# A change to a kernel

A Trainium2 kernel in Tile for eight cores. Each change is traced through the code before it is run; then its result is given, and at the end why.

## The inputs

From the reference program:

~~~python
kernel_name = 'mk_flamingo_gated_d2_seqx_r2_9564f7'
~~~

The reference program's inputs, by name, type and shape, before any split over the cores:

~~~text
x: bfloat16 [2, 1024, 512]
ctx_512: bfloat16 [2, 2048, 256]
g_xattn: bfloat16 [2]
g_ffn: bfloat16 [2]
L0_xattn_Wk: bfloat16 [512, 512]
L0_xattn_bk: bfloat16 [512]
L0_xattn_Wq: bfloat16 [512, 512]
L0_xattn_bq: bfloat16 [512]
L0_xattn_Wv: bfloat16 [512, 512]
L0_xattn_bv: bfloat16 [512]
L0_xattn_Wck: bfloat16 [256, 512]
L0_xattn_bck: bfloat16 [512]
L0_xattn_Wcq: bfloat16 [512, 512]
L0_xattn_bcq: bfloat16 [512]
L0_xattn_Wcv: bfloat16 [256, 512]
L0_xattn_bcv: bfloat16 [512]
L0_xattn_Wp: bfloat16 [512, 512]
L0_xattn_bp: bfloat16 [512]
L0_ffn_Ws: bfloat16 [512, 8]
L0_ffn_bs: bfloat16 [8]
L0_ffn_W1: bfloat16 [8, 512, 2048]
L0_ffn_b1: bfloat16 [8, 2048]
L0_ffn_W2: bfloat16 [8, 2048, 512]
L0_ffn_b2: bfloat16 [8, 512]
L1_xattn_Wq: bfloat16 [512, 512]
L1_xattn_bq: bfloat16 [512]
L1_xattn_Wk: bfloat16 [256, 512]
L1_xattn_bk: bfloat16 [512]
L1_xattn_Wv: bfloat16 [256, 512]
L1_xattn_bv: bfloat16 [512]
L1_xattn_Wo: bfloat16 [512, 512]
L1_xattn_bo: bfloat16 [512]
L1_ffn_Wr: bfloat16 [512, 8]
L1_ffn_W1: bfloat16 [8, 512, 2048]
L1_ffn_b1: bfloat16 [8, 2048]
L1_ffn_W2: bfloat16 [8, 2048, 512]
L1_ffn_b2: bfloat16 [8, 512]
~~~

## The kernel

This version passes the check below. Parts that the changes do not touch are left out, as marked.

~~~python
import concourse.bass as bass
from concourse import mybir
from concourse.kernels.custom_comms.mesh import tile_mesh_allgather_device, tile_mesh_alltoall_device
BF = mybir.dt.bfloat16
F32 = mybir.dt.float32
I32 = mybir.dt.int32
ACTF = mybir.ActivationFunctionType
OP = mybir.AluOpType
AX = mybir.AxisListType
RG = [list(range(8))]
ALL = ("core_a", "core_b", "hbm")
HG = ("core_b", "hbm")
SCALE = 1.0 / (32.0 ** 0.5)
EPS = 1e-5
PE, ACT = mybir.EngineType.PE, mybir.EngineType.Activation
NSUB = 32
NROUND = 5
BOUND = 1e18
def input_shard_spec():
    spec = {"x": ("core_a", None, None), "ctx_512": ("core_a", None, None)}
    for n in ("Wk", "Wq", "Wv", "Wck", "Wcq", "Wcv"):
        spec["L0_xattn_" + n] = (None, HG)
    for n in ("bk", "bq", "bv", "bck", "bcq", "bcv"):
        spec["L0_xattn_" + n] = (HG,)
    for l in ("L0", "L1"):
        spec[l + "_ffn_W1"] = (ALL, None, None)
        spec[l + "_ffn_W2"] = (ALL, None, None)
        spec[l + "_ffn_b1"] = (ALL, None)
        spec[l + "_ffn_b2"] = (ALL, None)
    return spec
class K:
    pass
def kernel(tc, ins, outs):
# ... lines 34 to 37 left out
    with tc.sbuf_pool(name="perm", bufs=1) as perm, tc.psum_pool(name="ps", bufs=1) as ps, order:
        s.perm, s.ps, s.out = perm, ps, outs[0]
        s.res = perm.tile([128, 2, 512], F32, name="res")
        with tc.sbuf_pool(name="kv1", bufs=1) as kv1:
            s.kv1 = kv1
            s.k1T = kv1.tile([128, 4, 2048], BF, name="k1T")
            s.v1 = kv1.tile([128, 16, 512], BF, name="v1")
            s.spare = []
            with tc.sbuf_pool(name="a0", bufs=1) as a0:
                attn0(s, a0)
            with tc.sbuf_pool(name="m0", bufs=1) as m0:
                moe(s, m0, 0, 256, ACTF.Gelu_apprx_tanh)
            with tc.sbuf_pool(name="a1", bufs=1) as a1:
                attn1(s, a1)
        with tc.sbuf_pool(name="m1", bufs=1) as m1:
            moe(s, m1, 1, 512, ACTF.Gelu)
def bank(s, n):
    if n % 4 < 2:
        return psum(s, "S", [128, 2, 512], bufs=2)[:, 0, :]
    return psum(s, "YD"[n % 4 - 2], [128, 512])[:]
def idle_work(s, n):
    for _ in range(min(n, len(s.spare))):
        s.spare.pop(0)()
def keep_warm(s, n):
    if n:
        t = psum(s, "Y", [128, 512])
    for _ in range(n):
        s.nc.tensor.matmul(t[:], lhsT=s.ones[:, 0:128], rhs=s.ones[:], start=True, stop=True)
def psum(s, tag, shape, dt=F32, bufs=1):
    return s.ps.tile(shape, dt, name=tag, tag=tag, bufs=bufs)
def band(s, name, dt, fill, op, keep, dims=(128,), step=1):
    nc = s.nc
    t = s.perm.tile([128, *dims], dt, name=name)
    nc.gpsimd.memset(t[:], keep)
    pat = [[step, dims[0]]] + [[0, d] for d in dims[1:]]
    nc.gpsimd.affine_select(out=t[:], in_=t[:], compare_op=op, fill=fill, base=0, pattern=pat, channel_multiplier=-1)
    return t
URGENT = ("L0_xattn_bq", "L0_xattn_bk", "L0_xattn_bcq", "L0_xattn_bck", "L0_xattn_bv", "L0_xattn_bcv")
LATER = ("L0_xattn_bp", "L1_xattn_bo", "L1_xattn_bq", "L1_xattn_bk", "L1_xattn_bv", "L0_ffn_b1", "L1_ffn_b1")
def bias_rows(s, names, eng, nm):
    rows = s.perm.tile([56, 128], BF, name="brows" + nm)
    at = {}
    r = 0
    for n in names:
        a = s.ins[n]
        a = a[0] if "b1" in n else a[:]
        c = a.shape[0] // 128
        eng.dma_start(out=rows[r : r + c, :], in_=a.rearrange("(n p) -> n p", p=128))
        at[n] = r
        r += c
    return rows, r, at
def bias_cols(s, rows, r, at, nm):
    pb = psum(s, "m", [128, 64], BF, bufs=2)
    s.nc.tensor.transpose(pb[:, 0:r], rows[0:r, :], s.ident[0:r, 0:r])
    t = s.perm.tile([128, 56], F32, name="bT" + nm)
    s.nc.vector.tensor_copy(t[:, 0:r], pb[:, 0:r])
    for n in at:
        s.bcol[n] = (t, at[n])
def consts(s):
    nc, perm = s.nc, s.perm
    s.bcol = {}
    s.ones = perm.tile([128, 512], BF, name="ones")
    nc.vector.memset(s.ones[:], 1.0)
    s.zero = perm.tile([1, 512], BF, name="zero")
    nc.vector.memset(s.zero[:], 0.0)
    s.ones_f = perm.tile([128, 128], F32, name="ones_f")
    nc.vector.memset(s.ones_f[:], 1.0)
    s.nhalf = perm.tile([128, 8], F32, name="nhalf")
    nc.vector.memset(s.nhalf[:], -0.5)
    s.dstep = perm.tile([128, NSUB - 1], F32, name="dstep")
    nc.vector.memset(s.dstep[:], -32.0)
    for lo, hi, d in ((1, 3, 2.0**-9), (3, 4, 2.0**-8), (5, 6, 2.0**-7), (9, 10, 2.0**-6), (17, 18, 2.0**-5)):
        nc.vector.memset(s.dstep[:, lo - 1 : hi - 1], -32.0 * (1.0 - d))
    s.ident = band(s, "ident", BF, 0.0, OP.is_equal, 1.0)
    s.causal = band(s, "causal", BF, 0.0, OP.is_ge, 3.0e38)
def small_loads(s):
    nc, perm, ins = s.nc, s.perm, s.ins
    s.late = bias_rows(s, LATER, nc.sync, "1")
    g = perm.tile([1, 4], BF, name="gates")
    nc.sync.dma_start(out=g[0:1, 0:2], in_=ins["g_xattn"][:].unsqueeze(0))
    nc.sync.dma_start(out=g[0:1, 2:4], in_=ins["g_ffn"][:].unsqueeze(0))
    s.g = g
    s.row = {}
    for n in ("L0_xattn_bp", "L1_xattn_bo", "L0_ffn_b2", "L1_ffn_b2", "L0_ffn_bs"):
        a = ins[n]
        d = a.shape[-1]
        t = perm.tile([1, d], BF, name="row_" + n)
        nc.sync.dma_start(out=t[:], in_=a[:] if len(a.shape) == 2 else a[:].unsqueeze(0))
        s.row[n] = t
def consts_late(s):
    nc, perm, ins = s.nc, s.perm, s.ins
    s.causalT = band(s, "causalT", BF, 3.0e38, OP.is_gt, -3.0e38)
    s.upper = band(s, "upper", BF, 0.0, OP.is_gt, 1.0)
    s.pick = band(s, "pick", BF, 0.0, OP.is_equal, 1.0, (16, 128))
    s.iota = perm.tile([128, 512], BF, name="iota")
    nc.gpsimd.iota(s.iota[:], pattern=[[1, 512]], base=-256, channel_multiplier=0, allow_small_or_imprecise_dtypes=True)
    s.kidx = perm.tile([128, 4], F32, name="kidx")
    nc.gpsimd.iota(s.kidx[:], pattern=[[128, 4]], base=-256, channel_multiplier=1, allow_small_or_imprecise_dtypes=True)
    s.cidx = perm.tile([128, NSUB - 1, 16], BF, name="cidx")
    nc.gpsimd.iota(s.cidx[:], pattern=[[1, NSUB - 1], [0, 16]], base=1, channel_multiplier=0, allow_small_or_imprecise_dtypes=True)
def gates(s):
    nc, perm = s.nc, s.perm
    gt = perm.tile([1, 4], F32, name="gt")
    nc.scalar.activation(gt[:], s.g[:], ACTF.Tanh)
    pg = psum(s, "m", [128, 4], F32, bufs=2)
    nc.tensor.matmul(pg[:], lhsT=s.ones_f[0:1, :], rhs=gt[:], start=True, stop=True)
    s.gate = perm.tile([128, 4], F32, name="gate")
    nc.vector.tensor_copy(s.gate[:], pg[:])
def bias(s, n, i=0):
    t, c = s.bcol[n]
    return t[:, c + i : c + i + 1]
def load_w(s, pool, n, kc, m, eng=None, tag=None):
    t = pool.tile([128, kc, m], BF, name="w_" + n, tag=tag or "w_" + n)
    a = s.ins[n]
    a = a[0] if len(a.shape) == 3 else a[:]
    (eng or s.nc.sync).dma_start(out=t[:], in_=a.rearrange("(c p) m -> p c m", p=128))
    return t
def ln_coef(s, pool, x, n, nm):
    nc = s.nc
    st = pool.tile([128, n, 6], F32, name="st" + nm)
    mv = pool.tile([128, n, 2], F32, name="mv" + nm)
    ve = pool.tile([128, n], F32, name="ve" + nm)
    rs = pool.tile([128, n], F32, name="rs" + nm)
# ... lines 161 to 167 left out
def ln_stat(s, pool, i, nm):
    if i == 0:
        s.st = pool.tile([128, 2, 6], F32, name="st" + nm)
        s.mv = pool.tile([128, 2, 2], F32, name="mv" + nm)
        s.ve = pool.tile([128, 2], F32, name="ve" + nm)
        s.rs = pool.tile([128, 2], F32, name="rs" + nm)
    s.nc.vector.bn_stats(s.st[:, i, :], s.res[:, i, :])
    s.nc.vector.bn_aggr(s.mv[:, i, :], s.st[:, i, :])
    s.nc.vector.tensor_scalar_add(s.ve[:, i : i + 1], s.mv[:, i, 1:2], EPS)
    s.nc.gpsimd.tensor_tensor(s.rs[:, i : i + 1], s.ve[:, i : i + 1], s.nhalf[:, 0:1], OP.pow)
def router_weights(s, l, pool):
    nc = s.nc
    w, bn, ws = ((s.wp, "L0_xattn_bp", s.ws[0]), (s.wo1, "L1_xattn_bo", s.ws[1]))[l]
    wT = s.kv1.tile([128, 4, 512], BF, name=f"wT{l}", tag="wT")
    hl = s.perm.tile([128, 2, 4, 8], BF, name=f"hl{l}")
    k = s.perm.tile([128, 24], F32, name=f"rk{l}")
    s.router[l] = (hl, k)
    def turn(jp):
        t = psum(s, "m", [128, 2, 512], BF, bufs=2)
        for jj in range(2):
            for c in range(4):
                nc.tensor.transpose(t[:, jj, 128 * c : 128 * c + 128], w[:, c, 256 * jp + 128 * jj : 256 * jp + 128 * jj + 128], s.ident[:])
        (nc.scalar.copy if l else nc.vector.tensor_copy)(wT[:, 2 * jp : 2 * jp + 2, :], t[:])
    def mult():
        t = psum(s, "m", [128, 64], bufs=2)
        for c in range(4):
            for j in range(4):
                nc.tensor.matmul(t[:, 8 * c : 8 * c + 8], lhsT=wT[:, j, 128 * c : 128 * c + 128], rhs=ws[:, j, :], start=j == 0, stop=j == 3)
        bb = pool.tile([128, 4, 128], BF, name=f"bb{l}")
        bt, bc = s.bcol[bn]
        nc.vector.tensor_copy(bb[:], bt[:, bc : bc + 4].unsqueeze(2).broadcast_to([128, 4, 128]))
        for j in range(4):
            nc.tensor.matmul(t[:, 32:40], lhsT=s.ones[:, 0:128], rhs=ws[:, j, :], start=j == 0, stop=j == 3)
        for j in range(4):
            nc.tensor.matmul(t[:, 40:48], lhsT=bb[:, j, :], rhs=ws[:, j, :], start=j == 0, stop=j == 3)
        nc.tensor.matmul(t[:, 48:56], lhsT=s.ones[0:1, 0:128], rhs=s.row["L0_ffn_bs"][:], start=True, stop=True)
        nc.vector.tensor_copy(k[:], t[:, 32:56])
        hi = hl[:, 0, :, :].rearrange("p c e -> p (c e)")
        nc.vector.tensor_copy(hi, t[:, 0:32])
        nc.vector.tensor_tensor(hl[:, 1, :, :].rearrange("p c e -> p (c e)"), t[:, 0:32], hi, OP.subtract)
    return [lambda: turn(0), lambda: turn(1), mult]
def router_old(s, l, pool, parts):
    nc = s.nc
    xT = [pool.tile([128, 4, 256], BF, name=f"roT{l}{u}") for u in range(len(parts))]
    def turn(u):
        t = psum(s, "m", [128, 4, 256], BF, bufs=2)
        for i in range(2):
            for c in range(4):
                nc.tensor.transpose(t[:, c, 128 * i : 128 * i + 128], parts[u][:, i, 128 * c : 128 * c + 128], s.ident[:])
        nc.vector.tensor_copy(xT[u][:], t[:])
    def mult():
        t = psum(s, "m", [128, 2, 8], bufs=2)
        n = 4 * len(parts)
        for i in range(2):
            for q in range(n):
                nc.tensor.matmul(t[:, i, :], lhsT=xT[q // 4][:, q % 4, 128 * i : 128 * i + 128], rhs=s.ws[l][:, q % 4, :], start=q == 0, stop=q == n - 1)
        s.old = s.perm.tile([128, 2, 8], F32, name=f"old{l}")
        k = s.router[l][1]
        nc.vector.scalar_tensor_tensor(s.old[:], k[:, 8:16].unsqueeze(1).broadcast_to([128, 2, 8]), s.gate[:, l : l + 1], t[:], OP.mult, OP.add)
    return [lambda u=u: turn(u) for u in range(len(parts))] + [mult]
def router_raw(s, l, yT):
    nc = s.nc
    hl = s.router[l][0]
    t = psum(s, "m", [128, 2, 8], bufs=2)
    for i in range(2):
        for q in range(8):
            nc.tensor.matmul(t[:, i, :], lhsT=yT[:, q % 4, 128 * i : 128 * i + 128], rhs=hl[:, q // 4, q % 4, :], start=q == 0, stop=q == 7)
    s.raw = s.perm.tile([128, 2, 8], F32, name="raw")
    nc.vector.scalar_tensor_tensor(s.raw[:], t[:], s.gate[:, l : l + 1], s.old[:], OP.mult, OP.add)
def inverse(s, pool, d, nm, chk, then=None):
    nc = s.nc
    dT = pool.tile([128, 16, 32], F32, name="dT" + nm)
    nc.vector.transpose(dT[:].rearrange("p a b -> p (a b)"), d)
    r = pool.tile([128, 16], F32, name="rT" + nm)
    nc.vector.reciprocal(r[:], dT[:, :, 0])
    jk = pool.tile([128, 16], F32, name="jk" + nm)
    nc.vector.scalar_tensor_tensor(jk[:], dT[:, :, 0], 1.0, r[:], OP.mult, OP.max, accum_out=chk)
    if then is not None:
        then()
    rb = pool.tile([128, 16, 32], F32, name="rB" + nm)
    nc.vector.tensor_copy(rb[:], r[:].unsqueeze(2).broadcast_to([128, 16, 32]))
    rc = pool.tile([128, 512], F32, name="rc" + nm)
    nc.vector.transpose(rc[:], rb[:].rearrange("p a b -> p (a b)"))
    return rc
def guard_flag(s, P, chk, n):
    nc = s.nc
    jk = P.tile([128, n], F32, name="okj")
    ok = P.tile([128, 1], F32, name="ok")
    nc.vector.tensor_scalar(jk[:], chk[:], BOUND, 0.0, OP.is_le, OP.add, accum_out=ok[:])
    t = psum(s, "m", [128, 8], bufs=2)
    nc.tensor.matmul(t[0:1, 0:1], lhsT=ok[:], rhs=s.ones_f[:, 0:1], start=True, stop=True)
    flag = P.tile([1, 1], I32, name="flag")
    nc.vector.tensor_scalar(flag[:], t[0:1, 0:1], 128.0 * n - 0.5, None, OP.is_lt)
    return flag
def guard(s, flag, body):
    keep_warm(s, 6)
    v = s.nc.values_load(flag[0:1, 0:1])
    with s.tc.If(v > 0, preferred_fallthrough_block=False):
        with s.tc.sbuf_pool(name="ex", bufs=1) as X:
            body(X)
def exact(s, P, srcs, outs, bcol):
    nc = s.nc
    hm = P.tile([128, 4], F32, name="xhm")
    hn = P.tile([128, 4], F32, name="xhn")
# ... lines 272 to 275 left out
    tbl = P.tile([128, 17], BF, name="xtbl")
    nc.vector.memset(tbl[:, 0:8], 3.0e38)
    nc.vector.memset(tbl[:, 8:17], -3.0e38)
    with s.tc.For_i(0, 32) as u:
        h, blk = u % 4, u // 4
        hs = P.tile([128, 2], F32, name="xhs")
        nc.vector.tensor_copy(hs[:, 0:1], hm[:, bass.ds(h, 1)])
        nc.vector.tensor_copy(hs[:, 1:2], hn[:, bass.ds(h, 1)])
        bt = P.tile([128, 1], F32, name="xbt")
        nc.vector.tensor_copy(bt[:], bcol(blk))
        yq = P.tile([128, 128], F32, name="xyq")
        for n, (qq, kk, vv, keys, diag) in enumerate(srcs):
            qm = P.tile([128, 128], BF, name="xqm")
            nc.vector.tensor_scalar(qm[:], qq[:, bass.ds(blk * 128, 128)], hs[:, 0:1], None, OP.mult)
            kk, vv = kk(blk), vv(blk)
            if diag:
                hl = P.tile([128, 2, 8], BF, name="xhl")
                nc.vector.tensor_copy(hl[:, 0, :], tbl[:, bass.ds(7 - blk, 8)])
                nc.vector.tensor_copy(hl[:, 1, :], tbl[:, bass.ds(8 - blk, 8)])
                mask = P.tile([128, 8, 128], BF, name="xmask")
                nc.vector.tensor_tensor(mask[:], s.causalT[:].unsqueeze(1).broadcast_to([128, 8, 128]), hl[:, 0, :].unsqueeze(2).broadcast_to([128, 8, 128]), OP.min)
                nc.vector.tensor_tensor(mask[:], mask[:], hl[:, 1, :].unsqueeze(2).broadcast_to([128, 8, 128]), OP.max)
            mx = P.tile([128, 2], F32, name="xmx")
            S = []
            for c in range(keys // 1024):
                t = psum(s, "S", [128, 2, 512], bufs=2)
                for b in range(2):
                    nc.tensor.matmul(t[:, b, :], lhsT=qm[:], rhs=kk[:, 1024 * c + 512 * b : 1024 * c + 512 * b + 512], start=True, stop=True)
                t = t[:].rearrange("p a b -> p (a b)")
                if diag:
                    nc.vector.tensor_tensor(t, t, mask[:].rearrange("p a b -> p (a b)"), OP.min)
                nc.vector.tensor_reduce(mx[:, c : c + 1], t, AX.X, OP.max)
                S.append(t)
            nm = P.tile([128, 1], F32, name="xnm")
            nc.vector.tensor_reduce(nm[:], mx[:, 0 : len(S)], AX.X, OP.max)
            nc.vector.tensor_scalar(nm[:], nm[:], -SCALE, None, OP.mult)
            p = P.tile([128, 2048], BF, name="xp")
            sm = P.tile([128, 2], F32, name="xsm")
            for c, t in enumerate(S):
                nc.scalar.activation(p[:, 1024 * c : 1024 * c + 1024], t, ACTF.Exp, scale=SCALE, bias=nm[:], accum_out=sm[:, c : c + 1])
            ri = P.tile([128, 1], F32, name="xri")
            nc.vector.tensor_reduce(ri[:], sm[:, 0 : len(S)], AX.X, OP.add)
            nc.vector.reciprocal(ri[:], ri[:])
            pT = P.tile([128, 8, 128], BF, name="xpT")
            y = psum(s, "Y", [128, 512])
            nt = keys // 128
            for k0 in range(0, nt, 8):
# ... lines 323 to 326 left out
                for j in range(8):
                    nc.tensor.matmul(y[:, 0:128], lhsT=pT[:, j, :], rhs=vv[:, k0 + j, :], start=k0 + j == 0, stop=k0 + j == nt - 1)
            if n == 0:
                nc.vector.tensor_scalar(yq[:], y[:, 0:128], ri[:], None, OP.mult)
            else:
                nc.vector.scalar_tensor_tensor(yq[:], y[:, 0:128], ri[:], yq[:], OP.mult, OP.add)
        yb = P.tile([128, 128], BF, name="xyb")
# ... lines 334 to 336 left out
        mine = P.tile([128, 128], F32, name="xyq")
        nc.vector.tensor_scalar(mine[:], t[:], bt[:], hs[:, 0:1], OP.add, OP.mult)
        for o, base in outs:
            old = P.tile([128, 128], F32, name="xold")
            nc.vector.tensor_scalar(old[:], o[:, bass.ds(blk * 128 + base, 128)], hs[:, 1:2], None, OP.mult)
            nc.vector.tensor_tensor(o[:, bass.ds(blk * 128 + base, 128)], old[:], mine[:], OP.add)
def attn0(s, P):
    nc, tc, ins = s.nc, s.tc, s.ins
    x = P.tile([128, 8, 512], BF, name="x")
    xr = ins["x"][0].rearrange("(n p) d -> p n d", p=128)
    ctx = P.tile([128, 16, 256], BF, name="ctx", tag="ctx")
    cr = ins["ctx_512"][0].rearrange("(n p) d -> p n d", p=128)
    def lx(h):
        nc.sync.dma_start(out=x[:, 2 * h : 2 * h + 2, :], in_=xr[:, 2 * h : 2 * h + 2, :])
    def lc(h):
        nc.sync.dma_start(out=ctx[:, 8 * h : 8 * h + 8, :], in_=cr[:, 8 * h : 8 * h + 8, :])
# ... lines 353 to 361 left out
    warm = P.tile([128, 8], F32, name="warm")
    nc.scalar.activation(warm[:], s.nhalf[:], ACTF.Exp)
    keep_warm(s, 16)
    wk = load_w(s, P, "L0_xattn_Wk", 4, 128)
    wq = load_w(s, P, "L0_xattn_Wq", 4, 128)
    wv = load_w(s, P, "L0_xattn_Wv", 4, 128)
    lx(2)
    lx(3)
    s.wk1 = load_w(s, s.kv1, "L1_xattn_Wk", 2, 512)
    s.wv1 = load_w(s, s.kv1, "L1_xattn_Wv", 2, 512)
    s.wp = load_w(s, s.perm, "L0_xattn_Wp", 4, 512)
    s.wq1 = load_w(s, s.perm, "L1_xattn_Wq", 4, 512)
# ... lines 374 to 377 left out
    xnT = P.tile([128, 4, 1024], BF, name="xnT")
    qT = P.tile([128, 1024], BF, name="qT")
    kT = P.tile([128, 1024], BF, name="kT")
    cqT = P.tile([128, 1024], BF, name="cqT")
    v = P.tile([128, 8, 128], BF, name="v")
    ctxT = s.ctxT = s.kv1.tile([128, 2, 2048], BF, name="ctxT")
    kcT = P.tile([128, 2048], BF, name="kcT")
    vc = P.tile([128, 16, 128], BF, name="vc")
    xns = {}
    def norm(h):
        xn = xns[h] = P.tile([128, 4, 512], BF, name="xn", tag="xn")
        for u in range(2):
            n0 = 4 * h + 2 * u
            mv, rs = ln_coef(s, P, x[:, n0 : n0 + 2, :], 2, f"a{h}{u}")
            for i in range(2):
                nc.vector.tensor_scalar(xn[:, 2 * u + i, :], x[:, n0 + i, :], mv[:, i, 0:1], rs[:, i : i + 1], OP.subtract, OP.mult)
    def xT(h, cp):
        t = psum(s, "m", [128, 2, 512], BF, bufs=2)
        for i in range(4):
            for cc in range(2):
                c = 2 * cp + cc
                nc.tensor.transpose(t[:, cc, 128 * i : 128 * i + 128], xns[h][:, i, 128 * c : 128 * c + 128], s.ident[:])
        if cp and h == 0:
            nc.vector.tensor_copy(xnT[:, 2, 0:512], t[:, 0, :])
            nc.scalar.copy(xnT[:, 3, 0:512], t[:, 1, :])
        else:
            nc.vector.tensor_copy(xnT[:, 2 * cp : 2 * cp + 2, 512 * h : 512 * h + 512], t[:])
    def halves(mult, done):
        t = []
        def first():
            t.append(psum(s, "m", [128, 512], bufs=2))
            mult(t[0], 0)
        def second():
            mult(t[0], 1)
            done(t[0])
        return [first, second]
    def proj(h, w, b, dst, eng="v"):
        def mult(t, u):
            for c in (2 * u, 2 * u + 1):
                nc.tensor.matmul(t[:], lhsT=w[:, c, :], rhs=xnT[:, c, 512 * h : 512 * h + 512], start=c == 0, stop=c == 3)
        def done(t):
            nc.vector.tensor_scalar_add(dst[:, 512 * h : 512 * h + 512], t[:], bias(s, b))
        return halves(mult, done)
    def projv(h):
        def mult(t, u):
            for i in (2 * u, 2 * u + 1):
                for c in range(4):
                    nc.tensor.matmul(t[:, 128 * i : 128 * i + 128], lhsT=xnT[:, c, 512 * h + 128 * i : 512 * h + 128 * i + 128], rhs=wv[:, c, :], start=c == 0, stop=c == 3)
        def done(t):
            nc.vector.tensor_copy(v[:, 4 * h : 4 * h + 4, :].rearrange("p i d -> p (i d)"), t[:])
        return halves(mult, done)
    def cT(g):
        t = psum(s, "m", [128, 2, 512], BF, bufs=2)
        for c in range(2):
            for i in range(4):
                nc.tensor.transpose(t[:, c, 128 * i : 128 * i + 128], ctx[:, 4 * g + i, 128 * c : 128 * c + 128], s.ident[:])
        (nc.scalar.copy if g < 1 else nc.vector.tensor_copy)(ctxT[:, :, 512 * g : 512 * g + 512], t[:])
    def ck(g):
        t = psum(s, "m", [128, 512], bufs=2)
        for c in range(2):
            nc.tensor.matmul(t[:], lhsT=wck[:, c, :], rhs=ctxT[:, c, 512 * g : 512 * g + 512], start=c == 0, stop=c == 1)
        if g < 1:
            nc.scalar.activation(kcT[:, 512 * g : 512 * g + 512], t[:], ACTF.Identity, bias=bias(s, "L0_xattn_bck"))
        else:
            nc.vector.tensor_scalar_add(kcT[:, 512 * g : 512 * g + 512], t[:], bias(s, "L0_xattn_bck"))
    def cv(g):
        t = psum(s, "m", [128, 4, 128], bufs=2)
        for i in range(4):
            for c in range(2):
                nc.tensor.matmul(t[:, i, :], lhsT=ctxT[:, c, 512 * g + 128 * i : 512 * g + 128 * i + 128], rhs=wcv[:, c, :], start=c == 0, stop=c == 1)
        (nc.scalar.copy if g < 1 else nc.vector.tensor_copy)(vc[:, 4 * g : 4 * g + 4, :], t[:])
    pid = nc.vector.partition_id()
    xo = P.tile([128, 2, 512], BF, name="xo")
    s.router = {}
    Q = ("L0_xattn_bq", qT)
    KK = ("L0_xattn_bk", kT)
    CQ = ("L0_xattn_bcq", cqT)
# ... lines 455 to 464 left out
    def own_tokens():
        nc.vector.tensor_copy(xo[:], x[:, bass.ds((pid % 4) * 2, 2), :])
        nc.gpsimd.tensor_copy(s.res[:], xo[:])
    fill = []
    def more(n, fs):
        fill.extend([("", f) for f in fs[:-1]] + [(n, fs[-1])])
    for g in (1, 2, 3):
        more(f"ck{g}", [lambda g=g: cT(g), lambda g=g: ck(g)])
        more(f"cv{g}", [lambda g=g: cv(g)])
        if g == 2:
            more("n1", [lambda: norm(1)])
    more("", [lambda: xT(1, 0), lambda: xT(1, 1)])
    more("cq1", proj(1, wcq, *CQ))
    more("k0", proj(0, wk, *KK))
    more("q0", proj(0, wq, *Q))
    more("v0", projv(0))
    more("k1", proj(1, wk, *KK))
    more("q1", proj(1, wq, *Q))
    more("v1", projv(1))
    more("", [lambda: (own_tokens(), bias_cols(s, *s.late, "1")), lambda: gates(s)] + router_weights(s, 0, P) + router_old(s, 0, P, [xo]))
    s.spare = kv1_pieces(s)
    for _ in range(10):
        more("", s.spare.pop(0)("m", nc.vector))
    done = {"cq0"}
    done |= {"ck0", "cv0"}
    def pop():
        if fill:
            n, f = fill.pop(0)
            f()
            done.add(n)
    def need(n):
        while n not in done:
            pop()
    bvs = P.tile([128, 1], F32, name="bvs")
    nc.vector.tensor_add(bvs[:], bias(s, "L0_xattn_bv"), bias(s, "L0_xattn_bcv"))
    ydup = P.tile([128, 8, 256], BF, name="ydup", tag="xn")
    chk = P.tile([128, 4], F32, name="chk")
    ysb = P.tile([128, 2, 512], F32, name="ysb")
    steps = []
    for qc, kind in ((0, 1), (1, 1), (0, 0), (1, 0)):
        n = 16 if kind else 4 * qc + 4
        for kt in range(n):
            off = 0 if kind else max(0, kt * 128 - qc * 512)
            for hp in range(2):
                steps.append((qc, kind, kt, hp, off, kt == 0, kt == n - 1))
    pairs = len(steps) // 2
    acc = {}
    def last_sums():
        w = router_weights(s, 1, s.kv1)
        s.late_kv = s.spare[19:]
        kv = [(lambda f=f: [g() for g in f("S", nc.scalar)]) for f in s.spare[:19]]
        s.spare = w[0:2] + kv[0:2] + w[2:3] + kv[2:]
        idle_work(s, 4)
        s.flag = guard_flag(s, P, chk, 4)
    def finish_job(qc, kind):
        y, d = acc.pop((qc, kind))
        c = 2 * qc + kind
        yc = P.tile([128, 512], F32, name="yc")
        e = nc.vector if c == 2 else nc.gpsimd
        (nc.scalar.copy if c == 2 else nc.vector.tensor_copy)(yc[:], y[:])
        rc = inverse(s, P, d[:], "0", chk[:, c : c + 1], last_sums if c == 2 else None)
        if kind:
            e.tensor_tensor(ysb[:, qc, :], yc[:], rc[:], OP.mult)
            e.tensor_tensor(ysb[:, qc, :], ysb[:, qc, :], bvs[:].broadcast_to([128, 512]), OP.add)
        else:
            e.tensor_tensor(yc[:], yc[:], rc[:], OP.mult)
            o = [ydup[:, u + 2 * qc : u + 2 * qc + 2, :].rearrange("p j t -> p (j t)") for u in (0, 4)]
            e.tensor_tensor(o[0], yc[:], ysb[:, qc, :], OP.add)
            e.tensor_copy(o[1], o[0])
    with tc.sbuf_pool(name="pp", bufs=6) as PP:
        live = {}
        def score(i):
            qc, kind, kt, hp, off, first, last = steps[i]
            if kind == 0:
                need("k%d" % qc)
                need("q%d" % qc)
                kk, qq = kT, qT
            else:
                need("cq%d" % qc)
                need("ck%d" % (kt // 4))
                kk, qq = kcT, cqT
            S = psum(s, "S", [128, 2, 512], bufs=2)
            p = PP.tile([128, 2, 512], BF, name="p")
            for hh in range(2):
                r = 32 * (2 * hp + hh)
                nc.tensor.matmul(S[:, hh, off:512], lhsT=kk[r : r + 32, 128 * kt : 128 * kt + 128],
                                 rhs=qq[r : r + 32, 512 * qc + off : 512 * qc + 512], start=True, stop=True, tile_position=(r, 0))
            nc.scalar.activation(p[:, :, off:512], S[:, :, off:512], ACTF.Exp, scale=SCALE)
            if kind == 0 and 128 * kt >= 512 * qc:
                nc.vector.tensor_tensor(p[:, :, off : off + 128], p[:, :, off : off + 128],
                                        s.causal[:].unsqueeze(1).broadcast_to([128, 2, 128]), OP.min)
            live[i] = p
        def values(j):
            qc, kind, kt, _, off, first, last = steps[2 * j]
            if kind == 0:
                need("v%d" % qc)
                vv = v
            else:
                need("cv%d" % (kt // 4))
                vv = vc
            if (qc, kind) not in acc:
                acc[qc, kind] = (psum(s, "Y", [128, 512]), psum(s, "D", [128, 512]))
            y, d = acc[qc, kind]
            ph = [live[2 * j], live[2 * j + 1]]
            for h in range(4):
                r = 32 * h
                nc.tensor.matmul(y[r : r + 32, off:512], lhsT=vv[:, kt, r : r + 32], rhs=ph[h // 2][:, h % 2, off:512], start=first, stop=last, tile_position=(0, r))
            for h in range(4):
                r = 32 * h
                nc.tensor.matmul(d[r : r + 32, off:512], lhsT=s.ones[:, 0:32], rhs=ph[h // 2][:, h % 2, off:512], start=first, stop=last, tile_position=(0, r))
            if last:
                finish_job(qc, kind)
        for j in range(pairs + 2):
            if j < pairs:
                score(2 * j)
                score(2 * j + 1)
            if j > 1:
                values(j - 2)
            pop()
            if j > 28 and j % 2:
                pop()
            if j == pairs - 1:
                while fill:
                    pop()
    def redo(X):
        yflat = ydup[:].rearrange("p j t -> p (j t)")
        exact(s, X, [(qT, lambda b: kT, lambda b: v, 1024, True), (cqT, lambda b: kcT, lambda b: vc, 2048, False)],
              [(yflat, 0), (yflat, 1024)], lambda b: bvs[:])
    guard(s, s.flag, redo)
    recv = P.tile([128, 8, 256], BF, name="yrecv", tag="ctx")
    tile_mesh_alltoall_device(tc, recv[:], ydup[:], replica_groups=RG)
    own = P.tile([128, 4, 256], BF, name="yown")
    idle_work(s, 4)
    keep_warm(s, 6)
    nc.vector.tensor_copy(own[:], recv[:, bass.ds((pid // 4) * 4, 4), :])
    proj_res(s, own, s.wp, "L0_xattn_bp", 0)
def proj_res(s, yT, w, b, l):
    nc = s.nc
    for i in range(2):
        t = psum(s, "m", [128, 512], bufs=2)
        nc.tensor.matmul(t[:], lhsT=s.ones[0:1, 0:128], rhs=s.row[b][:], start=True, stop=False)
        for c in range(4):
            nc.tensor.matmul(t[:], lhsT=yT[:, c, 128 * i : 128 * i + 128], rhs=w[:, c, :], start=False, stop=c == 3)
        nc.vector.scalar_tensor_tensor(s.res[:, i, :], t[:], s.gate[:, l : l + 1], s.res[:, i, :], OP.mult, OP.add)
        ln_stat(s, s.perm, i, f"m{l}")
    router_raw(s, l, yT)
    if l == 0:
        idle_work(s, 4)
    keep_warm(s, 12)
def load_ffn(s, l, after=None):
    s.ffn = []
    for n, kc, m in (("W1", 4, 2048), ("W2", 16, 512)):
        t = s.perm.tile([128, kc, m], BF, name=f"w_L{l}_{n}", tag="ffn" + n)
        if after is not None:
            s.nc.vector.tensor_copy(t[0:1, 0, 0:1], after)
        s.nc.sync.dma_start(out=t[:], in_=s.ins[f"L{l}_ffn_{n}"][0].rearrange("(c p) m -> p c m", p=128))
        s.ffn.append(t)
def moe(s, P, l, k, gelu):
    nc, tc = s.nc, s.tc
# ... lines 624 to 627 left out
    ng = P.tile([128, 2, 8], F32, name="ng")
    nl = P.tile([128, 2, 8], F32, name="nl")
# ... lines 630 to 636 left out
    mn = P.tile([128, 2], F32, name="mn")
    nc.vector.tensor_reduce(mn[:], nl[:], AX.X, OP.min)
    le = P.tile([128, 2, 8], F32, name="le")
    sm = P.tile([128, 2], F32, name="sm")
    for i in range(2):
        nc.scalar.activation(le[:, i, :], nl[:, i, :], ACTF.Exp, scale=-1.0, bias=mn[:, i : i + 1], accum_out=sm[:, i : i + 1])
    dummy = P.tile([128, 8], F32, name="dummy")
    nc.vector.reciprocal(sm[:], sm[:])
    pr = P.tile([128, 8, 2], F32, name="pr")
    nc.vector.tensor_tensor(pr[:].rearrange("p e i -> p i e"), le[:], sm[:].unsqueeze(2).broadcast_to([128, 2, 8]), OP.mult)
    pv = P.tile([128, 8, 2], F32, name="pv")
    tile_mesh_alltoall_device(tc, pv[:], pr[:], replica_groups=RG)
    xb = P.tile([128, 2, 512], BF, name="xb")
    nb = P.tile([128, 2], F32, name="nb")
    nc.gpsimd.tensor_tensor(nb[:], mv[:, :, 0], rs[:], OP.mult)
    nc.gpsimd.tensor_scalar(nb[:], nb[:], -1.0, None, OP.mult)
    for i in range(2):
        nc.scalar.activation(xb[:, i, :], res[:, i, :], ACTF.Identity, bias=nb[:, i : i + 1], scale=rs[:, i : i + 1])
    xall = P.tile([128, 8, 1024], BF, name="xall")
    tile_mesh_allgather_device(tc, xall[:], xb[:].rearrange("p i d -> p (i d)"), "R p f -> S p R f", replica_groups=RG)
    pv2 = pv[:].rearrange("p r i -> p (r i)")
    pbc, parts = spread(s, P, "p", pr[:].rearrange("p e i -> p (e i)"), nc.scalar.copy)
    nt = NSUB - 1
    w = P.tile([128, 16], F32, name="w0")
    ub = P.tile([128, 16], BF, name="ub0")
    nc.vector.tensor_scalar(ub[:], pv2, float(NSUB), None, OP.mult)
    nc.vector.tensor_scalar(w[:], pv2, float(NSUB), None, OP.mult)
    for rnd in range(NROUND):
        ge = P.tile([128, nt, 16], BF, name="ge", bufs=2)
        nc.vector.tensor_tensor(ge[:], ub[:].unsqueeze(1).broadcast_to([128, nt, 16]), s.cidx[:], OP.is_ge)
        cnt = psum(s, "m", [128, nt], bufs=2)
        for j in range(16):
            nc.tensor.matmul(cnt[:], lhsT=s.ones[:, 0:128], rhs=ge[:, :, j], start=j == 0, stop=j == 15)
        parts.pop(0)()
        idle_work(s, 1)
        keep_warm(s, 2 * l)
        if rnd == 3:
            nc.scalar.activation(dummy[:], le[:, 0, :], gelu)
        w32 = P.tile([128, 16], F32, name="w32", bufs=2)
        nc.vector.tensor_scalar(w32[:], w[:], float(NSUB), None, OP.mult)
        num = P.tile([128, 1], F32, name="num", bufs=2)
        jk = P.tile([128, nt], F32, name="jkc", bufs=2)
        nc.vector.scalar_tensor_tensor(jk[:], cnt[:], float(k), s.dstep[:], OP.is_ge, OP.mult, accum_out=num[:])
        if rnd < NROUND - 1:
            ub = P.tile([128, 16], BF, name="ub", bufs=2)
            nc.vector.tensor_scalar(ub[:], w32[:], num[:], None, OP.add)
        w = P.tile([128, 16], F32, name="w", bufs=2)
        nc.vector.tensor_scalar(w[:], w32[:], num[:], None, OP.add)
    sel = P.tile([128, 16], BF, name="sel")
    nc.vector.tensor_scalar(sel[:], w[:], 0.0, None, OP.is_ge)
    cum = P.tile([128, 16], F32, name="cum")
    nc.vector.tensor_tensor_scan(cum[:], s.ones_f[:, 0:16], sel[:], 0.0, OP.mult, OP.add)
    exc = P.tile([128, 16], BF, name="exc")
    nc.vector.tensor_tensor(exc[:], cum[:], sel[:], OP.subtract)
    if l:
        pw = psum(s, "m", [128, 16], bufs=2)
        nc.tensor.matmul(pw[:], lhsT=s.ones[:, 0:128], rhs=exc[:], start=True, stop=True)
        wi = P.tile([1, 16], I32, name="wi")
        nc.vector.tensor_scalar(wi[:], pw[0:1, :], float(k - 128), None, OP.min)
    pp = psum(s, "m", [128, 16], bufs=2)
    nc.tensor.matmul(pp[:], lhsT=s.upper[:], rhs=sel[:], start=True, stop=False)
    nc.tensor.matmul(pp[:], lhsT=s.ones[:, 0:128], rhs=exc[:], start=False, stop=True)
    far = P.tile([128, 16], F32, name="far")
    nc.vector.tensor_scalar(far[:], sel[:], -8192.0, 8192.0 - 256.0, OP.mult, OP.add)
    ni = 4 if l else 2
    pos = P.tile([128, 8, ni], F32, name="pos")
    pos2 = P.tile([128, 16], F32, name="pos2")
    nc.vector.tensor_tensor(pos2[:], pp[:], far[:], OP.add)
    nc.gpsimd.tensor_copy(pos[:, :, 0:2], pos2[:].rearrange("p (r i) -> p r i", i=2))
    if l:
        nc.scalar.copy(pos[:, :, 2:4], pw[:].rearrange("p (r i) -> p r i", i=2))
    posw = P.tile([128, 8, ni], F32, name="posw")
    tile_mesh_alltoall_device(tc, posw[:], pos[:], replica_groups=RG)
    if l:
        kt0 = P.tile([128, 8, 2], F32, name="kt0")
        nc.vector.tensor_scalar(kt0[:], posw[:, :, 2:4], 128.0, None, OP.is_ge)
        nc.vector.scalar_tensor_tensor(kt0[:], posw[:, :, 2:4], 256.0, kt0[:], OP.is_ge, OP.add)
        slot = P.tile([128, 8, 2], F32, name="slot")
        nc.vector.scalar_tensor_tensor(slot[:], kt0[:], -128.0, posw[:, :, 0:2], OP.mult, OP.add)
        ri = P.tile([1, 16], I32, name="ri")
# ... lines 717 to 720 left out
    oh = P.tile([128, 16, n], BF, name="oh")
    at = pos2[:]
    if l:
        rel = P.tile([128, 16], F32, name="rel")
        nc.vector.tensor_scalar(rel[:], pw[:], float(k - 128), None, OP.min)
        nc.vector.tensor_tensor(rel[:], pos2[:], rel[:], OP.subtract)
        at = rel[:]
# ... lines 728 to 731 left out
    if l:
        for c in range(4):
            nc.tensor.matmul(g[c][:, 0:k], lhsT=s.ones[0:1, 0:128], rhs=s.zero[:], start=True, stop=False, skip_group_check=True)
        _, v = nc.values_load_multi_w_load_instructions(wi[0:1, :], engines=(PE,), min_val=0, max_val=k - 128,
                                                        skip_runtime_bounds_check_because="a prefix count, cut at the maximum")
        where = [bass.ds(v[t], 128) for t in range(16)]
    for cs in ((0,), (1,), (2,), (3,)) if l else ((0, 1), (2, 3)):
        for t in range(16):
            for c in cs:
                nc.tensor.matmul(g[c][:, where[t]], lhsT=xall[:, t // 2, 512 * (t % 2) + 128 * c : 512 * (t % 2) + 128 * c + 128],
                                 rhs=oh[:, t, :], start=l == 0 and t == 0, stop=t == 15, skip_group_check=l == 1)
    xsT = P.tile([128, 4, k], BF, name="xsT")
    for c in range(4):
        (nc.scalar.copy if c % 2 else nc.vector.tensor_copy)(xsT[:, c, :], g[c][:, 0:k])
    w1, w2 = s.ffn
    hT = P.tile([128, 16, k], BF, name="hT")
    cw = P.tile([128, 2, 2048], BF, name="cw")
    for f in range(16):
# ... lines 750 to 753 left out
        if f == 1:
            posb, parts = spread(s, P, "q", posw2, nc.vector.tensor_copy)
        if f % 2 and parts:
            parts.pop(0)()
        if f == 11:
            for kt in range(2):
# ... lines 760 to 762 left out
    def second(kt, t, c0, c1):
        nc.tensor.matmul(t, lhsT=s.ones[0:1, 0:128], rhs=b2[:, c0:c1], start=True, stop=False)
        for f in range(16):
            nc.tensor.matmul(t, lhsT=hT[:, f, 128 * kt : 128 * kt + 128], rhs=w2[:, f, c0:c1], start=False, stop=f == 15)
    def send(dst, t, nm, stream):
        eo = P.tile([128, t.shape[-1]], BF, name="eo" + nm, bufs=2)
        nc.scalar.copy(eo[:], t)
        tile_mesh_allgather_device(tc, dst, eo[:], "R p f -> S p R f", replica_groups=RG, stream=stream)
    if l == 0:
        rcv = [P.tile([128, 8, 512], BF, name=f"rcv{kt}") for kt in range(2)]
        for kt in range(2):
            t = psum(s, "YD"[kt], [128, 512])
            second(kt, t[:], 0, 512)
            send(rcv[kt][:], t[:], "", "ab"[kt])
        nc.scalar.activation(dummy[:], hT[:, 15, 0:8], ACTF.Exp)
        acc = [bank(s, 2 * i) for i in range(2)]
        for kt in range(2):
            for i in range(2):
                for e in range(8):
                    nc.tensor.matmul(acc[i], lhsT=cw[:, kt, 256 * e + 128 * i : 256 * e + 128 * i + 128], rhs=rcv[kt][:, e, :],
                                     start=kt == 0 and e == 0, stop=kt == 1 and e == 7)
        for i in range(2):
            nc.vector.scalar_tensor_tensor(res[:, i, :], acc[i], gate, res[:, i, :], OP.mult, OP.add)
            ln_stat(s, s.perm, i, "b")
        return
    rcv = [P.tile([128, 4, 8, 256], BF, name=f"rcv{h}") for h in range(2)]
    for kt in range(4):
        if kt == 2:
            _, first = nc.values_load_multi_w_load_instructions(ri[0:1, :], engines=(PE,), min_val=0, max_val=4096,
                                                                skip_runtime_bounds_check_because="one of 0, 2048 and 4096")
        if kt < 3:
            t = psum(s, "D" if kt % 2 else "Y", [128, 512])
# ... lines 795 to 802 left out
    for h in range(2):
        flat = rcv[h][:].rearrange("p k e d -> p (k e d)")
        for i in range(2):
            acc = bank(s, 2 * h + i)[:, 0:256]
            for w in range(2):
                for e in range(8):
                    nc.tensor.matmul(acc, lhsT=cw[:, w, 256 * e + 128 * i : 256 * e + 128 * i + 128],
                                     rhs=flat[:, bass.ds(first[2 * e + i] + (2048 * w + 256 * e), 256)], start=w == 0 and e == 0, stop=w == 1 and e == 7)
            fin = P.tile([128, 256], BF, name=f"fin{i}{h}")
            nc.vector.scalar_tensor_tensor(fin[:], acc, gate, res[:, i, 256 * h : 256 * h + 256], OP.mult, OP.add)
            every = P.tile([128, 8, 256], BF, name=f"every{i}{h}")
# ... lines 814 to 817 left out
def spread(s, P, nm, col, copy):
    nc = s.nc
    cb = P.tile([128, 16], BF, name="cb" + nm)
    rT = P.tile([16, 128], BF, name="rT" + nm)
    dst = P.tile([128, 2048], BF, name="bc" + nm)
    def turn():
        copy(cb[:], col)
        t = psum(s, "m", [128, 128], BF, bufs=2)
        nc.tensor.transpose(t[0:16, :], cb[:], s.ident[:])
        copy(rT[:], t[0:16, :])
    def part(u):
        t = psum(s, "m", [128, 512], bufs=2)
        for j in range(4):
            nc.tensor.matmul(t[:, 128 * j : 128 * j + 128], lhsT=s.pick[0:16, 4 * u + j, :], rhs=rT[:], start=True, stop=True)
        copy(dst[:, 512 * u : 512 * u + 512], t[:])
    return dst, [turn] + [lambda u=u: part(u) for u in range(4)]
def kv1_pieces(s):
    nc = s.nc
    def split(tag, eng, mult, out, b):
        t = []
        def first():
            t.append(psum(s, tag, [128, 2, 512] if tag == "S" else [128, 512], bufs=2))
            t[0] = t[0][:, 0, :] if tag == "S" else t[0][:]
            mult(t[0], 0)
        def second():
            mult(t[0], 1)
            if eng is nc.scalar:
                nc.scalar.activation(out, t[0], ACTF.Identity, bias=b()) if b else nc.scalar.copy(out, t[0])
            elif b:
                nc.vector.tensor_scalar_add(out, t[0], b())
            else:
                nc.vector.tensor_copy(out, t[0])
        return [first, second]
    def key(m, g):
        def mult(t, c):
            nc.tensor.matmul(t, lhsT=s.wk1[:, c, 128 * m : 128 * m + 128], rhs=s.ctxT[:, c, 512 * g : 512 * g + 512], start=c == 0, stop=c == 1)
        return lambda tag, eng: split(tag, eng, mult, s.k1T[:, m, 512 * g : 512 * g + 512], lambda: bias(s, "L1_xattn_bk", m))
    def val(i):
        def mult(t, c):
            nc.tensor.matmul(t, lhsT=s.ctxT[:, c, 128 * i : 128 * i + 128], rhs=s.wv1[:, c, :], start=c == 0, stop=c == 1)
        return lambda tag, eng: split(tag, eng, mult, s.v1[:, i, :], None)
    return [key(m, g) for g in range(4) for m in range(4)] + [val(i) for i in range(16)]
def attn1(s, P):
# ... lines 861 to 864 left out
    xb = P.tile([128, 2, 512], BF, name="xb1")
    xT = P.tile([128, 4, 256], BF, name="xT1")
    qT = P.tile([128, 4, 256], BF, name="q1T")
    hi = P.tile([128, 2, 512], BF, name="hi")
    lo = P.tile([128, 2, 512], BF, name="lo")
    yT = P.tile([128, 4, 256], BF, name="y1T")
    chk = P.tile([128, 2], F32, name="chk1")
    live = {}
    steps = [(mp, kt, rp) for mp in range(2) for kt in range(16) for rp in range(2)]
    acc = {}
    for i in range(2):
        nc.vector.tensor_scalar(xb[:, i, :], res[:, i, :], mv[:, i, 0:1], rs[:, i : i + 1], OP.subtract, OP.mult)
    with tc.sbuf_pool(name="pp1", bufs=9) as PP:
        def query(m):
            t = psum(s, "m", [128, 256], bufs=2)
            for c in range(4):
                nc.tensor.matmul(t[:], lhsT=s.wq1[:, c, 128 * m : 128 * m + 128], rhs=xT[:, c, :], start=c == 0, stop=c == 3)
            nc.vector.tensor_scalar_add(qT[:, m, :], t[:], bias(s, "L1_xattn_bq", m))
        def score(i):
            mp, kt, rp = steps[i]
            if i % 3 < 2:
                S = psum(s, "S", [128, 2, 2, 256], bufs=2)
                S = [S[:, rr] for rr in range(2)], S
            else:
                S = [psum(s, "m", [128, 2, 256], bufs=2)[:] for _ in range(2)], None
            p = PP.tile([128, 2, 2, 256], BF, name="p1")
            for mm in range(2):
                for rr in range(2):
                    r = 32 * (2 * rp + rr)
                    m = 2 * mp + mm
                    nc.tensor.matmul(S[0][rr][:, mm, :], lhsT=s.k1T[r : r + 32, m, 128 * kt : 128 * kt + 128], rhs=qT[r : r + 32, m, :],
                                     start=True, stop=True, tile_position=(r, 0))
            live[i] = p, S
        def expo(i):
            p, (parts, whole) = live[i]
            if whole is not None:
                nc.scalar.activation(p[:], whole[:], ACTF.Exp, scale=SCALE)
            else:
                for rr in range(2):
                    nc.scalar.activation(p[:, rr], parts[rr], ACTF.Exp, scale=SCALE)
        def values(j):
            mp, kt, _ = steps[2 * j]
            first, last = kt == 0, kt == 15
            if first:
                acc[mp] = psum(s, "Y", [128, 2, 256]), psum(s, "D", [128, 2, 256])
            y, d = acc[mp]
            for heads in (0,), (1, 2, 3):
                for mm in range(2):
                    m = 2 * mp + mm
                    for h in heads:
                        r = 32 * h
                        nc.tensor.matmul(y[r : r + 32, mm, :], lhsT=s.v1[:, kt, 128 * m + r : 128 * m + r + 32], rhs=live[2 * j + h // 2][0][:, h % 2, mm, :],
                                         start=first and mm == 0, stop=last, tile_position=(0, r), skip_group_check=True)
            for h in range(4):
                r = 32 * h
                nc.tensor.matmul(d[r : r + 32, :, :], lhsT=s.ones[:, 0:32], rhs=live[2 * j + h // 2][0][:, h % 2, :, :], start=first, stop=last, tile_position=(0, r))
        def last_sums():
            keep_warm(s, 8)
            s.flag = guard_flag(s, P, chk, 2)
        def finish(mp):
            y, d = acc[mp]
            yf = P.tile([128, 2, 256], F32, name="yf1", bufs=2)
            (nc.scalar.copy if mp else nc.vector.tensor_copy)(yf[:], y[:])
            rc = inverse(s, P, d[:].rearrange("p a b -> p (a b)"), "1", chk[:, mp : mp + 1], last_sums if mp else None)
            nc.vector.tensor_tensor(yf[:].rearrange("p a b -> p (a b)"), yf[:].rearrange("p a b -> p (a b)"), rc[:], OP.mult)
            for mm in range(2):
                m = 2 * mp + mm
                nc.vector.tensor_scalar_add(yT[:, m, :], yf[:, mm, :], bias(s, "L1_xattn_bv", m))
# ... lines 933 to 946 left out
        fill = [lambda: query(2), lambda: query(3)] + [lambda p=p: [f() for f in p("m", nc.vector)] for p in s.late_kv] + router_old(s, 1, P, [hi, lo])
# ... lines 948 to 964 left out
    def redo(X):
        def keys(b):
            t = X.tile([128, 2048], BF, name="xk")
            nc.vector.tensor_copy(t[:], s.k1T[:].rearrange("p m t -> p (m t)")[:, bass.ds((b // 2) * 2048, 2048)])
            return t
        def vals(b):
            t = X.tile([128, 16, 128], BF, name="xv")
            nc.vector.tensor_copy(t[:], s.v1[:, :, bass.ds((b // 2) * 128, 128)])
            return t
        bt, bc = s.bcol["L1_xattn_bv"]
        exact(s, X, [(qT[:].rearrange("p m t -> p (m t)"), keys, vals, 2048, False)], [(yT[:].rearrange("p m t -> p (m t)"), 0)],
              lambda b: bt[:, bass.ds(b // 2 + bc, 1)])
# ... lines 977 to 979 left out
~~~

## The check

Each version is built for the chip and then run in the instruction-level simulator with its race detector on. The run must end, and the outputs must be finite and agree with the reference within bounds. A version can fail by a data race, a semaphore race, a deadlock, NaN or inf, wrong values, a read of memory that it has not written, or a refusal by the build. The simulator fills memory that was never written with NaN and refuses most reads of bytes that still belong to an earlier tile. Tile gives a tile its slot at its first write; tiles of one tag take their slots in the order in which the code first writes them, while other ready work may be reordered; a deadlock over slots is found when the kernel is built.

## Change 1, to the kernel above

~~~diff
--- before.py
+++ after.py
@@ -504,10 +504,8 @@
     for qc, kind in ((0, 1), (1, 1), (0, 0), (1, 0)):
         n = 16 if kind else 4 * qc + 4
         for kt in range(n):
-            off = 0 if kind else max(0, kt * 128 - qc * 512)
-            for hp in range(2):
-                steps.append((qc, kind, kt, hp, off, kt == 0, kt == n - 1))
-    pairs = len(steps) // 2
+            steps.append((qc, kind, kt, 0 if kind else max(0, kt * 128 - qc * 512), kt == 0, kt == n - 1))
+    pairs = len(steps)
     acc = {}
     def last_sums():
         w = router_weights(s, 1, s.kv1)
@@ -531,10 +529,10 @@
             o = [ydup[:, u + 2 * qc : u + 2 * qc + 2, :].rearrange("p j t -> p (j t)") for u in (0, 4)]
             e.tensor_tensor(o[0], yc[:], ysb[:, qc, :], OP.add)
             e.tensor_copy(o[1], o[0])
-    with tc.sbuf_pool(name="pp", bufs=6) as PP:
+    with tc.sbuf_pool(name="pp", bufs=3) as PP:
         live = {}
-        def score(i):
-            qc, kind, kt, hp, off, first, last = steps[i]
+        def score(j):
+            qc, kind, kt, off, first, last = steps[j]
             if kind == 0:
                 need("k%d" % qc)
                 need("q%d" % qc)
@@ -543,19 +541,23 @@
                 need("cq%d" % qc)
                 need("ck%d" % (kt // 4))
                 kk, qq = kcT, cqT
-            S = psum(s, "S", [128, 2, 512], bufs=2)
-            p = PP.tile([128, 2, 512], BF, name="p")
-            for hh in range(2):
-                r = 32 * (2 * hp + hh)
-                nc.tensor.matmul(S[:, hh, off:512], lhsT=kk[r : r + 32, 128 * kt : 128 * kt + 128],
-                                 rhs=qq[r : r + 32, 512 * qc + off : 512 * qc + 512], start=True, stop=True, tile_position=(r, 0))
-            nc.scalar.activation(p[:, :, off:512], S[:, :, off:512], ACTF.Exp, scale=SCALE)
-            if kind == 0 and 128 * kt >= 512 * qc:
-                nc.vector.tensor_tensor(p[:, :, off : off + 128], p[:, :, off : off + 128],
-                                        s.causal[:].unsqueeze(1).broadcast_to([128, 2, 128]), OP.min)
-            live[i] = p
+            p = live[j] = PP.tile([128, 4, 512], BF, name="p")
+            diag = kind == 0 and 128 * kt >= 512 * qc
+            for u in range(2):
+                lo = max(0, off - 256 * u)
+                if lo >= 256:
+                    continue
+                S = psum(s, "S", [128, 2, 512], bufs=2)[:].rearrange("p a (b q) -> p (a b) q", b=2)
+                for h in range(4):
+                    r = 32 * h
+                    nc.tensor.matmul(S[:, h, lo:256], lhsT=kk[r : r + 32, 128 * kt : 128 * kt + 128],
+                                     rhs=qq[r : r + 32, 512 * qc + 256 * u + lo : 512 * qc + 256 * u + 256], start=True, stop=True, tile_position=(r, 0))
+                nc.scalar.activation(p[:, :, 256 * u + lo : 256 * u + 256], S[:, :, lo:256], ACTF.Exp, scale=SCALE)
+                if diag and off // 256 == u:
+                    nc.vector.tensor_tensor(p[:, :, off : off + 128], p[:, :, off : off + 128],
+                                            s.causal[:].unsqueeze(1).broadcast_to([128, 4, 128]), OP.min)
         def values(j):
-            qc, kind, kt, _, off, first, last = steps[2 * j]
+            qc, kind, kt, off, first, last = steps[j]
             if kind == 0:
                 need("v%d" % qc)
                 vv = v
@@ -565,21 +567,21 @@
             if (qc, kind) not in acc:
                 acc[qc, kind] = (psum(s, "Y", [128, 512]), psum(s, "D", [128, 512]))
             y, d = acc[qc, kind]
-            ph = [live[2 * j], live[2 * j + 1]]
+            p = live.pop(j)
             for h in range(4):
                 r = 32 * h
-                nc.tensor.matmul(y[r : r + 32, off:512], lhsT=vv[:, kt, r : r + 32], rhs=ph[h // 2][:, h % 2, off:512], start=first, stop=last, tile_position=(0, r))
+                nc.tensor.matmul(y[r : r + 32, off:512], lhsT=vv[:, kt, r : r + 32], rhs=p[:, h, off:512], start=first, stop=last, tile_position=(0, r))
             for h in range(4):
                 r = 32 * h
-                nc.tensor.matmul(d[r : r + 32, off:512], lhsT=s.ones[:, 0:32], rhs=ph[h // 2][:, h % 2, off:512], start=first, stop=last, tile_position=(0, r))
+                nc.tensor.matmul(d[r : r + 32, off:512], lhsT=s.ones[:, 0:32], rhs=p[:, h, off:512], start=first, stop=last, tile_position=(0, r))
             if last:
                 finish_job(qc, kind)
-        for j in range(pairs + 2):
+        lag = 1
+        for j in range(pairs + lag):
             if j < pairs:
-                score(2 * j)
-                score(2 * j + 1)
-            if j > 1:
-                values(j - 2)
+                score(j)
+            if j >= lag:
+                values(j - lag)
             pop()
             if j > 28 and j % 2:
                 pop()
~~~

### Trace

**Step 1. Diff, hunk by hunk.**
- `steps`: one entry per `(qc, kind, kt)`; `hp` goes away; `pairs = len(steps)`.
- Pool `pp`: `bufs=6` becomes `bufs=3`; tile `p` becomes `[128, 4, 512]` BF.
- `score(j)`: all four heads are handled, looping over query halves `u`. Each half takes one tag `S` tile, still `[128, 2, 512]` F32, viewed as four 256-column strips. The matmuls keep `tile_position=(r, 0)`. The `Exp` and the causal `min` cover four heads.
- `values(j)`: reads `p[:, h, off:512]` from `live.pop(j)`; tags `Y` and `D` are unchanged.
- Main loop: `lag = 1` replaces a lag of two; `score(j)`, then `values(j - lag)`.

**Step 2. Step counts.** The four jobs give 16 + 16 + 4 + 8 = 44 entries. Formerly there were 88 with `pairs = 88 // 2 = 44`. The loop now runs j = 0..44 instead of 0..45. The drain `if j == pairs - 1` still falls at j = 43, and the last `values(43)` runs at j = 44. That call reaches `finish_job(1, 0)`, c = 2, whose `last_sums` uses `s.spare`. `fill` is already empty by then, so the router and own-token pieces have been issued. The order closes.

**Step 3. Space and slots of `pp`.** Before: 6 × 2 × 512 × 2 B = 12288 B per partition. After: 3 × 4 × 512 × 2 B = 12288 B. There is no growth. At j = 5, `score(5)` writes its tile while tile 4 is unread and tile 3 has had its last reader, `values(3)`, issued at j = 4. Two live tiles against three slots leave no cycle. At j = 44 nothing new is allocated.

**Step 4. Is every byte of `p` that `values` reads written?** Reads are `p[:, h, off:512]`.
- off = 0: u = 0 writes 0..256, u = 1 writes 256..512.
- off = 128: u = 0 has lo = 128 and writes 128..256; u = 1 has lo = max(0, -128) = 0 and writes 256..512.
- off = 256: u = 0 has lo = 256 and takes `continue`; u = 1 writes 256..512.
- off = 384: u = 1 has lo = 128 and writes 384..512.

`Exp` reads `S[:, :, lo:256]`, exactly what the four matmuls wrote. The mask condition `off // 256 == u` gives u = 0 for 0 and 128, and u = 1 for 256 and 384. The 128 columns from `off` lie inside that half each time. `S` data, mask and `p` columns agree.

**Step 5. Operand forms.** The rearrange `"p a (b q) -> p (a b) q"` with b = 2 has strides 512, 256 and 1, so `(a b)` merges into a step of 256 with count 4. Strip h begins at fp32 column 256h: strips 0 and 1 fill the tile's first 2 KiB bank, strips 2 and 3 its second. Each matmul output is at most 256 fp32, inside one bank. The ACT read across both banks has the same extent as before. The mask operand broadcasts to `[128, 4, 128]`, matching `p[:, :, off : off + 128]`. All these forms are legal.

**Step 6. Do the `start=True` flags harm a neighbouring strip?** Strip 1's `start=True` clears written-bits over the bank that also holds strip 0. Bits are cleared and data is kept, and strip 0 is finished by its single `start=True, stop=True` matmul. Nothing accumulates on it later. The flag itself loses no data.

**Step 7. Which row tiles write which bank, and when?** In the old code `S[:, hh, off:512]` sent row tile r = 32·(2hp) to one bank and r = 32·(2hp+1) to the other. Each bank had one row tile per `S` tile.

Now, at j = 0 (qc 0, kind 1, kt 0), u = 0, lo = 0:
- h = 0: K rows 0..31, `tile_position=(0, 0)`, output `S[:, 0, 0:256]`, bank 0, all 128 partitions.
- h = 1: K rows 32..63, `tile_position=(32, 0)`, output `S[:, 1, 0:256]`, bank 0, all 128 partitions.
- h = 2: position (64, 0), bank 1.
- h = 3: position (96, 0), bank 1.

Heads 0 and 1 are therefore adjacent TensorE instructions in different row tiles, writing one bank in the same four quadrants; heads 2 and 3 do the same in the other bank.

Could something order them? Their columns are disjoint, so no data dependency asks for a wait, and both are on one queue. The Trainium skill's TensorE page states that matmuls in distinct row groups run concurrently, starting about 4 ns apart. Completion order does not separate writes that overlap in time.

The skill's PSUM page says that different row tiles cannot access one PSUM bank at the same time and that software must keep them apart. It reports a `PSUM_COLLISION` for two such writes in one bank and quadrant at 4 or more fp32 columns per matmul. Here each has 256. Tile gives two TensorE instructions queue order only, which does not cover row tiles, and both strips sit in a single tile, so allocation does not separate them either. No line closes this.

**Step 8. Middle and last trips.** At j = 35 (qc 0, kind 0, kt 3) off = 384, so only u = 1 runs, with lo = 128: heads 0 and 1 write columns 128..256 and 384..512 of bank 0. At j = 43 the shape is the same. The pairing recurs throughout.

The comparison inside the file is `attn1`: `S[0][rr][:, mm, :]` with r depending on `rr` keeps one row tile per bank, and the two strips in that bank share the row group. That is the layout the change gives up.

**Step 9. The other PSUM users.** `y[r : r + 32, ...]` and `d[r : r + 32, ...]` use column tiles `(0, r)`, so different heads write different quadrants. Different column tiles may share a bank. First matmul per quadrant has off = 0 (kt = 0), so the accumulation begins over the full width. With lag 1, job (1, 1)'s `Y` and `D` are first written in `values(16)`, after `finish_job(0, 1)` has issued its reads; the tag order closes that.

**Step 10. `need` and the fill list.** `score(32)` needs `k0` and `q0`, which stand after `xT(1, 0)`, `xT(1, 1)` in `fill`, so the readers of the last `xn` tile are issued before `ydup` (tag `xn`) gets its first write in `finish_job(0, 0)`, at `values(35)`. `values` needs `cv` pieces by name, and all names exist. No slot cycle appears.

**Step 11. Weighing.** Indexing, coverage, slots and space all close. The open fault is the pair of unordered row-tile writes into one PSUM bank, met at the first `score(0)` between h = 0 and h = 1, and repeated in every step. It does not depend on the scheduler, because the pair sits in distinct row groups with nothing between. The forecast is a PSUM bank conflict reported as a data race; the remaining chance is that the check does not model this overlap.

Verdict before the run: it fails with a data race (chance of passing: 10 in 100).

### Result

The version failed with a data race.

~~~text
concourse.bass_interp.WorkerRaceCondition: Worker process crashed during simulation: 1 (exit code 1), 2 (exit code 1), 3 (exit code 1), 4 (exit code 1), 5 (exit code 1), 6 (exit code 1), 7 (exit code 1), 8 (exit code 1)
Worker 1 raised bass_rust.PsumBankConflict: PSUM bank conflict (core 0): PE WRITE(S_338) and the earlier PE WRITE(S_338) both use PSUM bank 3, partitions 0-31, and nothing orders them: the earlier instruction is PE instruction #112 and engine PE is only synchronized with PE instructions through #94. PSUM collision: two Tensor Engine matmuls from different row tiles (stationary operands at SBUF partitions 0 and 32, tiling mode 32x128) write the same PSUM bank quadrant (partitions 0-127 and 0-127) without ordering. The PE array runs different row tiles of one tiling mode concurrently; on trn2 th [cut]
Prior Instruction I-339 :  PE Matmult wait:S[DVE_88]>=31 out=[dt.float32@S_338_set:[[1024, 128], [1, 256]]] in=[dt.bfloat16@cqT_220_set:[[1024, 32], [1, 256]], dt.bfloat16@kcT_223_set:[[2048, 32], [1, 128]]] start_tensor_calc=True stop_tensor_calc=True tile_size=(32, 128) tile_position=(0, 0) ldweights=False  layer=timed_kernel
Current Instruction I-340 :  PE Matmult out=[dt.float32@S_338_set+256:[[1024, 128], [1, 256]]] in=[dt.bfloat16@cqT_220_set+32768:[[1024, 32], [1, 256]], dt.bfloat16@kcT_223_set+65536:[[2048, 32], [1, 128]]] start_tensor_calc=True stop_tensor_calc=True tile_size=(32, 128) tile_position=(32, 0) ldweights=False  layer=timed_kernel
Prior Instruction Traceback:
File "kernel.py", line 47, in kernel
attn0(s, a0)
File "kernel.py", line 582, in attn0
score(j)
File "kernel.py", line 553, in score
nc.tensor.matmul(S[:, h, lo:256], lhsT=kk[r : r + 32, 128 * kt : 128 * kt + 128],
~~~

## Trying a fix

Step 7 found this fault: I-339 (position (0, 0), h = 0) and I-340 (position (32, 0), h = 1, output `+256`) both write `S_338` in bank 3, unordered. A repair must give each bank of an `S` tile one row tile; splitting by head pair does so.

~~~diff
--- before.py
+++ after.py
@@ -545,16 +545,13 @@
             diag = kind == 0 and 128 * kt >= 512 * qc
             for u in range(2):
-                lo = max(0, off - 256 * u)
-                if lo >= 256:
-                    continue
-                S = psum(s, "S", [128, 2, 512], bufs=2)[:].rearrange("p a (b q) -> p (a b) q", b=2)
-                for h in range(4):
-                    r = 32 * h
-                    nc.tensor.matmul(S[:, h, lo:256], lhsT=kk[r : r + 32, 128 * kt : 128 * kt + 128],
-                                     rhs=qq[r : r + 32, 512 * qc + 256 * u + lo : 512 * qc + 256 * u + 256], start=True, stop=True, tile_position=(r, 0))
-                nc.scalar.activation(p[:, :, 256 * u + lo : 256 * u + 256], S[:, :, lo:256], ACTF.Exp, scale=SCALE)
-                if diag and off // 256 == u:
-                    nc.vector.tensor_tensor(p[:, :, off : off + 128], p[:, :, off : off + 128],
-                                            s.causal[:].unsqueeze(1).broadcast_to([128, 4, 128]), OP.min)
+                S = psum(s, "S", [128, 2, 512], bufs=2)
+                for hh in range(2):
+                    r = 32 * (2 * u + hh)
+                    nc.tensor.matmul(S[:, hh, off:512], lhsT=kk[r : r + 32, 128 * kt : 128 * kt + 128],
+                                     rhs=qq[r : r + 32, 512 * qc + off : 512 * qc + 512], start=True, stop=True, tile_position=(r, 0))
+                nc.scalar.activation(p[:, 2 * u : 2 * u + 2, off:512], S[:, :, off:512], ACTF.Exp, scale=SCALE)
+            if diag:
+                nc.vector.tensor_tensor(p[:, :, off : off + 128], p[:, :, off : off + 128],
+                                        s.causal[:].unsqueeze(1).broadcast_to([128, 4, 128]), OP.min)
         def values(j):
             qc, kind, kt, off, first, last = steps[j]
~~~

Each bank of an `S` tile now takes one head, and a later tile in its slot waits for the `Exp`. Both pairs fill `p[:, 0:4, off:512]`, all that `values` reads, before one four-head `min`. Space stays at 12288 B in `pp` and four banks for `S`; each step still takes one `p` tile and keeps lag 1. The remaining risk is a fault in the new issue order that the first stop hid, which the recounted slots and `need` calls do not show. Chance of passing: 91 in 100.

The patched version passed the check.

The pass confirms the cause for the printed pair: with one row tile per bank of an `S` tile, the check, in which the simulator's race detector ran, reports no conflict; this version was not run on a chip. The patch cures the fault and adds no wait of its own. It keeps the single step, the four-head `p` and `lag = 1`, and gives up the query halves and their four-head `Exp`. The "must" above the patch is too strict: one row tile per bank is one repair, and an ordering that makes the second row tile's write wait for the first to complete would also meet the rule. No other printed place needs mending.

## Why change 1 failed

The deciding rule is on the Trainium skill's PSUM page: different row tiles must not write one bank at the same time, and software must keep them apart. Before the change, `S[:, hh, off:512]` gave each bank one row tile, and a reused slot waited for the earlier `Exp`. A chip would be harmed: that page measured `PSUM_COLLISION` at 4 or more columns per matmul.

The trace in hindsight. The forecast was right, and step 7 decided it. The printed pair also bears out step 11's first meeting in `score(0)`.

One side remark in step 5 is false: the ACT read "has the same extent as before". That holds at `off` = 0 (2·512 = 4·256 = 1024 columns). At `off` = 384 the old read covers 2·128 = 256 columns and the new one 4·128 = 512. The legality finding is untouched.

Step 11's doubt whether the check models row-tile overlap is settled: it does. The patched version keeps the 44 steps, the three `pp` slots, `lag = 1` and the `fill` order, so its pass bears out steps 2, 3 and 10 to the end of the run. Step 4's coverage by query halves was not tested: the failing version stopped at `score(0)`, and the patched version writes `p` by head pairs instead.

To carry over. When a change moves matmul outputs within PSUM, list for each 2 KiB bank the row tiles (`tile_position` rows) that write it. Two matmuls from different row tiles that write one bank and quadrant can collide, even on disjoint columns and one queue, unless something orders the second after the first has completed.
